# A change to a kernel

A Trainium2 kernel in raw Bass. Each change is traced through the code before it is run; then its result is given, and at the end why.

## The inputs

From the reference program:

~~~python
kernel_name = 'mk_conv_preact_d2_conv_nchw64_r2_425499'
~~~

The reference program's inputs, by name, type and shape:

~~~text
x: float32 [16, 32, 128, 128]
L0_conv_att_w1: float32 [17, 32]
L0_conv_bn_gamma: float32 [17]
L0_conv_bn_beta: float32 [17]
L0_conv_att_w2: float32 [4, 17]
L0_conv_weight: float32 [4, 32, 1, 3, 3]
L0_conv_conv1_w: float32 [32, 32]
L0_conv_conv1_b: float32 [32]
L1_conv_w_hidden: float32 [192, 32]
L1_conv_w_dw: float32 [192, 1, 3, 3]
L1_conv_norm_w: float32 [64]
L1_conv_norm_b: float32 [64]
L1_conv_w_out: float32 [32, 64]
~~~

## The kernel

This version passes the check below. Parts that the changes do not touch are left out, as marked.

~~~python
from contextlib import ExitStack
from itertools import islice
import numpy as np
import concourse.bass as bass
from concourse import mybir
EPS = 1e-5
TEMPERATURE = 30.0
X_SCALE = 256.0
TINY = 1e-30
TABLES = {"tables": (("identity", 128), ("inverse", 128), ("w_out", 64)),
          "weights": (("quarter_mean", 128), ("tap_group", 32), ("w1", 128), ("w2", 4), ("dyn_w", 12), ("conv1", 32),
                      ("bias_row", 96), ("gamma", 1), ("beta", 1), ("hidden_qk", 32), ("dw_qk", 9), ("hidden_v", 32),
                      ("dw_v", 9), ("norm_w", 1), ("norm_b", 1))}
def constants():
    p = np.arange(128)
    same_channel = (p[:, None] % 32 == p[None, :] % 32).astype(np.float32)
    out = {"identity": np.eye(128, dtype=np.float32), "quarter_mean": same_channel / 4}
    group = np.zeros((128, 32), np.float32)
    for g in range(3):
        group[32 * g:32 * g + 32, g] = 1
    out["tap_group"] = group
    support = np.zeros((4, 130, 128), np.float32)
# ... lines 23 to 43 left out
    out["inverse"] = np.tile(both, (2, 1)).astype(np.float32)
    return out
def build(nc, t, out):
    f32, f16 = mybir.dt.float32, mybir.dt.float16
    ALU, ACT, X_AXIS = mybir.AluOpType, mybir.ActivationFunctionType, mybir.AxisListType.X
    x = t["x"]
    NB, C, H, W = x.shape
    PIX = H * W
    Q = 4
    QPIX = PIX // Q
    NCH = QPIX // 512
    WP = W + 2
    HALF = H // 2 + 2
    WIN = 100
    LAST = 2 * NB - 1
    def dram(name, shape, dt):
        return nc.dram_tensor(name, shape, dt, kind="Internal").ap()
# ... lines 61 to 63 left out
    with ctx:
        def sb(name, cols, dt=f32, rows=128):
            return ctx.enter_context(nc.sbuf_tensor(name, [rows, cols], dt))[:, :]
        banks = [ctx.enter_context(nc.psum_tensor(f"bank{i}", [128, 512], f32))[:, :] for i in range(8)]
        def semaphore(name):
            return ctx.enter_context(nc.semaphore(name))
        def positive(value):
            return not isinstance(value, int) or value > 0
        s_small_in = semaphore("small_in")
        s_support_in = [semaphore(f"support_in{s}") for s in range(2)]
        s_x3_mid_in = [semaphore(f"x3_mid_in{s}") for s in range(2)]
        s_x3_left_in = [semaphore(f"x3_left_in{s}") for s in range(2)]
        s_xr_in = semaphore("xr_in")
        s_x2_out = [semaphore(f"x2_out{s}") for s in range(2)]
        s_xn_out = semaphore("xn_out")
        s_transforms_in = semaphore("transforms_in")
        s_xs_in = [semaphore(f"xs_in{s}") for s in range(2)]
        s_res_in = semaphore("res_in")
        s_out_stored = semaphore("out_stored")
        s_x3_zero = [semaphore(f"x3_zero{s}") for s in range(2)]
        s_pads_zero = semaphore("pads_zero")
        s_pool_consts = semaphore("pool_consts")
        s_win_room = semaphore("win_room")
        s_hwin_zero = semaphore("hwin_zero")
        s_prep = semaphore("prep")
        s_prep_qk = semaphore("prep_qk")
        s_prep_v = semaphore("prep_v")
        s_qk_t = semaphore("qk_t")
        s_v_t = semaphore("v_t")
        s_hidden_hi = semaphore("hidden_hi")
        s_v_hi = semaphore("v_hi")
        s_low_parts = semaphore("low_parts")
        s_taps_mm = semaphore("taps_mm")
        s_taps = semaphore("taps")
        s_g_mm = semaphore("g_mm")
        s_g_ready = semaphore("g_ready")
        s_st = {k: semaphore(f"st{k}") for k in (1, 2)}
        s_mv = {k: semaphore(f"mv{k}") for k in (1, 2)}
        s_mean_mm = {k: semaphore(f"mean_mm{k}") for k in (1, 2)}
        s_dev = {k: semaphore(f"dev{k}") for k in (1, 2)}
        s_varq = {k: semaphore(f"varq{k}") for k in (1, 2)}
        s_var_mm = {k: semaphore(f"var_mm{k}") for k in (1, 2)}
        s_ve = {k: semaphore(f"ve{k}") for k in (1, 2)}
        s_rstd = {k: semaphore(f"rstd{k}") for k in (1, 2)}
        s_shift1 = semaphore("shift1")
        s_quarter_xn = semaphore("quarter_xn")
        s_pooled_mm = semaphore("pooled_mm")
        s_pooled = semaphore("pooled")
        s_hid_mm = semaphore("hid_mm")
        s_hid = semaphore("hid")
        s_hid_relu = semaphore("hid_relu")
        s_logit_mm = semaphore("logit_mm")
        s_neg_max = semaphore("neg_max")
        s_neg_max_t = semaphore("neg_max_t")
        s_gate_exp = semaphore("gate_exp")
        s_gate_den = semaphore("gate_den")
        s_gate = semaphore("gate")
        s_chan_scale = semaphore("chan_scale")
        s_exps = semaphore("exps")
        s_exp_inv = semaphore("exp_inv")
        s_att = semaphore("att")
        s_att_mm = semaphore("att_mm")
        s_att_all = semaphore("att_all")
        s_agg = semaphore("agg")
        s_mean_w = semaphore("mean_w")
        s_corr_mm = semaphore("corr_mm")
        s_conv_w = semaphore("conv_w")
        s_edges = semaphore("edges")
        s_right_act = semaphore("right_act")
        s_right_dve = semaphore("right_dve")
        s_conv_mm = semaphore("conv_mm")
        s_x2_ready = semaphore("x2_ready")
        s_scale2 = semaphore("scale2")
        s_shift2 = semaphore("shift2")
        s_xh_ready = semaphore("xh_ready")
        s_x2n_ready = semaphore("x2n_ready")
        s_xl_ready = semaphore("xl_ready")
        s_win_ready = semaphore("win_ready")
        s_hidden_mm = semaphore("hidden_mm")
        s_h_ready = semaphore("h_ready")
        s_q_mm = semaphore("q_mm")
        s_q_copied = semaphore("q_copied")
        s_k_mm = semaphore("k_mm")
        s_prod_ready = semaphore("prod_ready")
        s_inverse_mm = semaphore("inverse_mm")
        s_y_ready = semaphore("y_ready")
        s_part_sums = semaphore("part_sums")
        s_sums = semaphore("sums")
        s_neg_mu = semaphore("neg_mu")
        s_y_centred = semaphore("y_centred")
        s_squared = semaphore("squared")
        s_sq_sums = semaphore("sq_sums")
        s_var_eps = semaphore("var_eps")
        s_root = semaphore("root")
        s_y_norm = semaphore("y_norm")
        s_turned = semaphore("turned")
        s_t_copied = semaphore("t_copied")
        s_v_mm = semaphore("v_mm")
        s_gated = semaphore("gated")
        s_project_mm = semaphore("project_mm")
        s_res_done = semaphore("res_done")
        def at(ap, offset, *dims):
            return bass.AP(tensor=ap.tensor, offset=ap.offset + offset, ap=[ap.ap[0]] + [list(d) for d in dims])
        v_banks = [banks[3], banks[5], banks[7]]
# ... lines 168 to 170 left out
        WORDS = 53200
        arena = sb("arena", WORDS)
        top = [0]
        def take(cols, dt=f32):
            words = cols if dt == f32 else (cols + 1) // 2
            a = arena[:, top[0]:top[0] + words]
            top[0] += words
            assert top[0] <= WORDS, top[0]
            return a if dt == f32 else a.bitcast(dt)
        def take_tables(name):
            pack, first = take(t[name].shape[1]), 0
            for n, cols in TABLES[name]:
                small[n] = pack[:, first:first + cols]
                first += cols
            return pack
        small = {}
        packs = {"tables": take_tables("tables")}
        ident = small["identity"]
        hidden_w = take(128, f16)
        v_w = take(9 * 64, f16)
        dw_t = take(128)
        powers = take(8)
        tiny = {n: take(c) for n, c in (("v_scale", 1), ("v_shift", 1), ("part_sums", 64), ("neg_mu", 64),
                                        ("sq_sums", 16), ("var_eps", 16), ("rstd", 16))}
        phases = top[0]
        x3 = [take((H + 2) * W) for _ in range(2)]
        xr = take(QPIX)
# ... lines 198 to 215 left out
        Y = take(64 * 64)
# ... lines 217 to 219 left out
        tap_rows = arena[:, phases + 4608:phases + 4736]
        G_q = take(64 * 64)
        G_k = take(64 * 128)
        squares = take(1024)
        q_sb = [take(512) for _ in range(2)]
        prod = [take(1024) for _ in range(2)]
        xs = [take(HALF * WP, f16) for _ in range(2)]
# ... lines 227 to 231 left out
        def right_shift(s, i):
            first, rows = (1 + 16 * i) * W, 16
            return (at(x3[s][0:32, :], first + 1, [W, rows], [1, W - 1]), at(x3[s][32:64, :], first, [W, rows], [1, W - 1]))
        def slots(engine, slot):
            def batch(b):
                return (b, b // 2, b % 2) if 0 <= b < NB else None
            for b in range(-1, 2):
                slot(batch(b - 2), batch(b - 1), batch(b), batch(b + 1))
            with engine.Fori(1, NB // 2 - 1) as pair:
                for odd in range(2):
                    slot((2 * pair + odd - 2, pair - 1, odd), (2 * pair + odd - 1, pair + odd - 1, 1 - odd),
                         (2 * pair + odd, pair, odd), (2 * pair + odd + 1, pair + odd, 1 - odd))
            for b in range(NB - 2, NB + 2):
                slot(batch(b - 2), batch(b - 1), batch(b), batch(b + 1))
        @block.sync
        def _(sp):
            def load_middle(b, n, s):
                sp.dma_start(x3[s][32:64, W:W + PIX], x[b].rearrange("c h w -> c (h w)")).then_inc(s_x3_mid_in[s], 16)
            def load_left(b, n, s):
                sp.dma_start(x3[s][64:96, W:W + PIX - 1], x[b].rearrange("c h w -> c (h w)")[:, 1:PIX]).then_inc(s_x3_left_in[s], 16)
            def store_xn(b):
                sp.wait_ge(s_xl_ready, 4 * (b + 1))
                for part, buf in ((0, xh), (1, xl)):
                    for q in range(Q):
                        sp.dma_start(xn_d[b, part, :, 1 + q * (H // Q):1 + (q + 1) * (H // Q), :].rearrange("c h w -> c (h w)"),
                                     buf[32 * q:32 * q + 32, :]).then_inc(s_xn_out, 16)
            def load_xr(b):
                flat = x[b].rearrange("c h w -> c (h w)")
                for q in range(Q):
                    sp.dma_start(xr[32 * q:32 * q + 32, :], flat[:, q * QPIX:(q + 1) * QPIX]).then_inc(s_xr_in, 16)
            def load_transforms():
                for buf, name in ((spectra, "spectra"), (row_mask, "row_mask"), (tap_rows, "tap_rows")):
                    rows, cols = t[name].shape
                    sp.dma_start(buf[0:rows, 0:cols], t[name]).then_inc(s_transforms_in, 16)
            def load_xs(b, half):
                for g in range(4):
                    src = xn_d[b, g % 2, :, half * (H // 2):half * (H // 2) + HALF, :].rearrange("c h w -> c (h w)")
                    sp.dma_start(xs[half][32 * g:32 * g + 32, :], src).then_inc(s_xs_in[half], 16)
            def load_first_half():
                sp.wait_ge(s_x2_out[0], 64 * NB // 2)
                sp.wait_ge(s_xn_out, 128 * (NB - 1) + 32)
                load_xs(0, 0)
# ... lines 274 to 308 left out
            def image_rows(base, b, half, jr, s):
                first = (half * 8 + 2 * s + jr) * 8 * W
                return base[b, :, half * (PIX // 2):(half + 1) * (PIX // 2)].rearrange(
                    "c (l r) -> c l r", l=2)[:, :, first - half * (PIX // 2):first - half * (PIX // 2) + 8 * W]
            def load_res(b, half):
                for jr in range(2):
                    for s in range(2):
                        p0 = 64 * jr + 32 * s
                        sp.dma_start(res[p0:p0 + 32, :].rearrange("p (l r) -> p l r", l=2),
                                     image_rows(x2_d, b, half, jr, s)).then_inc(s_res_in, 16)
            def store_res(b, half):
                for jr in range(2):
                    for s in range(2):
                        p0 = 64 * jr + 32 * s
                        sp.dma_start(image_rows(out.rearrange("b c h w -> b c (h w)"), b, half, jr, s),
                                     res[p0:p0 + 32, :].rearrange("p (l r) -> p l r", l=2)).then_inc(s_out_stored, 16)
# ... lines 325 to 328 left out
            def unit_dma(u, prev, here, nxt):
                sp.wait_ge(s_v_mm, 8 * u)
                if nxt is not None:
                    load_xs(*nxt)
                sp.wait_ge(s_res_done, 4 * u)
                store_res(*prev)
                sp.wait_ge(s_out_stored, 64 * u)
                if here is not None:
                    load_res(*here)
# ... lines 338 to 344 left out
        def _(pool):
# ... lines 346 to 351 left out
            def clear(s):
                for i, row in enumerate((0, H + 1)):
                    pool.memset(x3[s][0:96, row * W:row * W + W], 0.0).then_inc(s_x3_zero[s], 1)
                    pool.wait_ge(s_x3_zero[s], i + 1)
                pool.memset(at(x3[s][0:32, :], W, [W, H]), 0.0).then_inc(s_x3_zero[s], 1)
                pool.wait_ge(s_x3_zero[s], 3)
                pool.memset(x3[s][96:128, :], 0.0).then_inc(s_x3_zero[s], 1)
                pool.wait_ge(s_x3_zero[s], 4)
            clear(0)
            def root(b, k):
                pool.wait_ge(s_ve[k], b + 1)
                pool.tensor_tensor(tiny[f"rstd{k}"], tiny[f"ve{k}"], powers[:, 0:1], ALU.pow).then_inc(s_rstd[k], 1)
                pool.wait_ge(s_rstd[k], b + 1)
            def slot_roots(older, prev, here, after):
                if prev is not None:
                    root(prev[0], 2)
                if after is not None:
                    root(after[0], 1)
                    if prev is None and here is None:
                        clear(1)
                elif here is not None:
                    pool.wait_ge(s_x2_ready, NCH * (NB - 1))
                    pool.memset(hwin[96:128, 0:64 * 128], 0.0).then_inc(s_hwin_zero, 1)
                    pool.wait_ge(s_hwin_zero, 1)
            slots(pool, slot_roots)
            pool.wait_ge(s_xl_ready, 4 * NB)
            for s in range(2):
                pool.memset(win[s][:, 16 * WIN:1632].bitcast(f32), 0.0).then_inc(s_win_room, 1)
            pool.wait_ge(s_win_room, 2)
            def roots(u):
                for p in range(8):
                    pool.wait_ge(s_var_eps, 8 * u + p + 1)
                    slot = slice(8 * (p % 2), 8 * (p % 2) + 8)
                    pool.tensor_tensor(tiny["rstd"][:, slot], tiny["var_eps"][:, slot], powers, ALU.pow).then_inc(s_root, 1)
                    pool.wait_ge(s_root, 8 * u + p + 1)
            with pool.Fori(0, 2 * NB) as u:
                roots(u)
        @block.tensor
        def _(pe):
# ... lines 391 to 394 left out
            pe.transpose(banks[6][:, 0:128], prep_qk, ident)
            pe.transpose(banks[6][0:9, 128:256], tiny["dw_qk_s"], ident).then_inc(s_qk_t, 1)
            pe.wait_ge(s_prep_v, 1)
            for tap in range(9):
# ... lines 399 to 472 left out
            def hidden_group(u, g, ring):
# ... lines 474 to 477 left out
                if positive(32 * u + g + 1 - ring):
                    pe.wait_ge(s_h_ready, 32 * u + g + 1 - ring)
                w = win[g // 4 % 2]
                for i in range(4):
                    first = (4 * (g % 4) + i) * WIN
                    mm = pe.matmul(banks[g % ring][:, 128 * i:128 * i + 128], w[:, first:first + 128], hidden_w,
                                   start=True, stop=True)
                mm.then_inc(s_hidden_mm, 1)
            def v_chunk(u, half, k, jr, groups, between, before_last=None):
                chunk = 2 * k + jr
                if chunk == 0:
                    pe.wait_ge(s_prod_ready, 16 * u + 14)
                if chunk in (1, 2):
                    pe.wait_ge(s_y_ready, 8 * (u + 1) - 2 + chunk)
                if chunk > 2:
                    pe.wait_ge(s_gated, 8 * u + chunk - 2)
                for tap in range(9):
                    if tap == 8 and before_last is not None:
                        before_last()
                    dy, dx = tap // 3, tap % 3
                    for s in range(2):
                        row = 8 * (2 * s + jr) + dy
                        mm = pe.matmul(v_banks[chunk % 3][64 * s:64 * s + 64, :], v_w[:, 64 * tap:64 * tap + 64],
                                       at(xs[half], row * WP + 32 * k + dx, [32 * WP, 2], [WP, 8], [1, 32]),
                                       start=tap == 0, stop=tap == 8)
                    if (tap + 1) * groups // 9 > tap * groups // 9:
                        between()
                mm.then_inc(s_v_mm, 1)
            def turn(u, k, jr):
                pe.wait_ge(s_y_norm, 8 * u + 2 * k + jr + 1)
                if k + jr > 0:
                    pe.wait_ge(s_t_copied, 8 * u + 2 * k + jr)
                for i in range(4):
                    tr = pe.transpose(t_bank[:, 128 * i:128 * i + 128],
                                      at(Y, 8 * k + 4 * jr + i, [32, 128]), ident)
                tr.then_inc(s_turned, 1)
            def project(u, k):
                if k > 0:
                    pe.wait_ge(s_res_done, 4 * u + k)
                for jr in range(2):
                    pe.wait_ge(s_gated, 8 * u + 2 * k + jr + 1)
                    mm = pe.matmul(f_bank[64 * jr:64 * jr + 64, :], small["w_out"], gated[jr], start=True, stop=True)
                mm.then_inc(s_project_mm, 1)
            def front(u, half, tail):
                groups = iter(range(32 if u is not None else 0))
                def hidden(n=1):
                    for g in islice(groups, n):
                        hidden_group(u, g, 4 if tail is None else 3)
                if tail is None:
                    hidden(32)
                    return
                v_half = 1 - half
                hidden(3)
                v_chunk(tail, v_half, 0, 1, 9, hidden)
                turn(tail, 0, 0)
                v_chunk(tail, v_half, 1, 0, 4, hidden)
                turn(tail, 0, 1)
                hidden(1)
                for k in range(1, 4):
                    v_chunk(tail, v_half, k, 1, 3, hidden)
                    project(tail, k - 1)
                    turn(tail, k, 0)
                    if k < 3:
                        v_chunk(tail, v_half, k + 1, 0, 3, hidden)
                    if k < 3 or u is None:
                        turn(tail, k, 1)
            def spectral(u, half, tail):
                def q_octet(m):
                    if positive(8 * u + m - 1):
                        pe.wait_ge(s_q_copied, 8 * u + m - 1)
                    for pair in range(4):
                        for par in range(2):
                            ch = 8 * m + 2 * pair + par
                            mm = pe.matmul(banks[m % 2][64 * par:64 * par + 64, 128 * pair:128 * pair + 128],
                                           G_q[:, 64 * ch:64 * ch + 64], hwin[:, 128 * ch:128 * ch + 128], start=True, stop=True)
                    mm.then_inc(s_q_mm, 1)
                def k_quad(n, octet=None):
                    if positive(16 * u + n - 2):
                        pe.wait_ge(s_prod_ready, 16 * u + n - 2)
                    if n == 1 and tail is not None:
                        pe.wait_ge(s_gated, 8 * u - 1)
                    if n == 2 and tail is not None:
                        pe.wait_ge(s_t_copied, 8 * u)
                    for pair in range(2):
                        for part in range(2):
                            if octet is not None and pair == 1 and part == 1:
                                inverse_inputs(octet)
                            for par in range(2):
                                ch = 4 * n + 2 * pair + par
                                mm = pe.matmul(k_banks[n % 3][64 * par:64 * par + 64, 256 * part + 128 * pair:256 * part + 128 * pair + 128],
                                               G_k[0:WIN, 128 * ch + 64 * part:128 * ch + 64 * part + 64],
                                               hwin[0:WIN, 128 * (64 + ch):128 * (64 + ch) + 128], start=True, stop=True)
                    mm.then_inc(s_k_mm, 1)
                def inverse_inputs(m):
                    pe.wait_ge(s_prod_ready, 16 * u + 2 * m + 2)
                    if m % 2 == 0 and positive(8 * u + m):
                        pe.wait_ge(s_y_ready, 8 * u + m)
                    if m == 0 and tail is not None:
                        pe.wait_ge(s_gated, 8 * u)
                def inverse_octet(m):
                    for part in range(2):
                        for par in range(2):
                            for lam in range(2):
                                mm = pe.matmul(i_banks[par][64 * lam:64 * lam + 64, 256 * (m % 2):256 * (m % 2) + 256],
                                               small["inverse"][64 * par:64 * par + 64, 64 * part:64 * part + 64],
                                               at(prod[m % 2][64 * par:64 * par + 64, :], 256 * part + 64 * lam, [512, 2], [128, 2], [1, 64]),
                                               start=part == 0, stop=part == 1)
                    mm.then_inc(s_inverse_mm, 1)
                pe.wait_ge(s_h_ready, 32 * (u + 1))
                q_octet(0)
                if tail is not None:
                    turn(tail, 3, 1)
                for m in range(8):
                    if m < 7:
                        q_octet(m + 1)
                    if m == 0:
                        k_quad(0)
                    else:
                        k_quad(2 * m, m - 1)
                        inverse_octet(m - 1)
                    k_quad(2 * m + 1)
                    if m == 0 and tail is not None:
                        project(tail, 3)
                v_chunk(u, half, 0, 0, 0, None, lambda: inverse_inputs(7))
                inverse_octet(7)
# ... lines 603 to 614 left out
        def _(act):
# ... lines 616 to 622 left out
            def evacuate(here, k):
                b, n, s = here
                if k % 2 == 0 and positive(4 * (b - 2) + k // 2 + 1):
                    act.wait_ge(s_xl_ready, 4 * (b - 2) + k // 2 + 1)
                act.wait_ge(s_conv_mm, NCH * b + k + 1)
                act.activation(x2[s][:, 512 * k:512 * k + 512], banks[k % 4], ACT.Copy).then_inc(s_x2_ready, 1)
            SHIFTED_BY_ACT = {2: (3, 4), 3: (5, 6), 5: (7,)}
            def norm(prev, i):
                if prev is not None:
                    b, n, s = prev
                    act.wait_ge(s_shift2, b + 1)
                    act.wait_ge(s_x2_out[s], 64 * (n + 1))
                    piece = x2[s][:, QPIX // 2 * i:QPIX // 2 * (i + 1)]
                    act.activation(piece, piece, ACT.Identity, bias=tiny["shift2"], scale=tiny["scale2"]).then_inc(s_x2n_ready, 1)
            def high(prev, i):
                if prev is not None:
                    b, n, s = prev
                    rows = slice(16 * i, 16 * i + 16)
                    act.wait_ge(s_x2n_ready, 2 * b + 1 + i)
                    act.wait_ge(s_xn_out, 128 * b + 32)
                    act.activation(xh.rearrange("p (h w) -> p h w", w=WP)[:, rows, 1:W + 1],
                                   x2[s].rearrange("p (h w) -> p h w", w=W)[:, rows, :], ACT.Copy).then_inc(s_xh_ready, 1)
            def shift_right(after, i):
                if after is not None:
                    b, n, s = after
                    act.wait_ge(s_x3_mid_in[s], 16 * (n + 1))
                    dst, src = right_shift(s, i)
                    act.activation(dst, src, ACT.Copy).then_inc(s_right_act, 1)
# ... lines 651 to 671 left out
            for i in range(24):
                act.wait_ge(s_g_mm, i + 1)
                dst = k_rows[:, :, 8 * i:8 * i + 8] if i < 16 else q_rows[:, :, 8 * i - 128:8 * i - 120]
                act.activation(dst, banks[i % 4].rearrange("p (m c) -> p c m", m=8), ACT.Copy).then_inc(s_g_ready, 1)
            act.wait_ge(s_hwin_zero, 1)
            h_rows = hwin.rearrange("p (c j) -> p c j", j=128)
            Y_out = Y.rearrange("p (s c j) -> p c s j", s=2, j=32)
            Y_sq = Y.rearrange("p (s c j) -> p s c j", s=2, j=32)
            def windows_out(u, g, ring):
                pr, k = g // 4, g % 4
                first = 64 * (pr // 4) + 32 * (pr // 2 % 2) + 8 * k + 4 * (pr % 2)
                act.wait_ge(s_hidden_mm, 32 * u + g + 1)
                act.activation(h_rows[0:WIN, :, first:first + 4],
                               banks[g % ring][0:WIN, :].rearrange("p (i c) -> p c i", i=4), ACT.Copy).then_inc(s_h_ready, 1)
            def square(u, p):
                act.wait_ge(s_y_centred, 8 * u + p + 1)
                if p > 1:
                    act.wait_ge(s_sq_sums, 8 * u + p - 1)
                act.activation(squares[:, 512 * (p % 2):512 * (p % 2) + 512].rearrange("p (s c j) -> p s c j", s=2, j=4),
                               Y_sq[:, :, :, 4 * p:4 * p + 4], ACT.Square).then_inc(s_squared, 1)
            def turned_out(u, k, jr):
                act.wait_ge(s_turned, 8 * u + 2 * k + jr + 1)
                if k > 0:
                    act.wait_ge(s_project_mm, 4 * u + k)
                for lam in range(2):
                    ins = act.activation(at(gated[jr], 256 * lam, [32, 8], [8, 4], [1, 8]),
                                         at(banks[4], 64 * lam, [8, 8], [128, 4], [1, 8]), ACT.Identity,
                                         bias=tiny["v_shift"], scale=tiny["v_scale"])
                ins.then_inc(s_t_copied, 1)
            def front(u, tail):
                groups = iter(range(32 if u is not None else 0))
                def some(n):
                    for g in islice(groups, n):
                        windows_out(u, g, 4 if tail is None else 3)
                if tail is None:
                    some(32)
                    return
                some(4)
                square(tail, 0)
                some(1)
                square(tail, 1)
                some(4)
                square(tail, 2)
                for p, groups_before in enumerate((3, 4, 4, 3, 3, 3, 3)):
                    some(groups_before)
                    turned_out(tail, p // 2, p % 2)
                    if p + 3 < 8:
                        square(tail, p + 3)
                if u is None:
                    turned_out(tail, 3, 1)
            def spectral(u, tail):
                if tail is not None:
                    turned_out(tail, 3, 1)
                for m in range(8):
                    act.wait_ge(s_q_mm, 8 * u + m + 1)
                    if positive(16 * u + 2 * m - 2):
                        act.wait_ge(s_prod_ready, 16 * u + 2 * m - 2)
                    act.activation(q_sb[m % 2], banks[m % 2], ACT.Copy).then_inc(s_q_copied, 1)
                    if m % 2 == 1 and m >= 3:
                        inverse_out(u, m // 2 - 1)
                inverse_out(u, 3)
            def inverse_out(u, e):
                act.wait_ge(s_inverse_mm, 8 * u + 2 * e + 2)
                for par in range(2):
                    act.activation(Y_out[:, 16 * e + par:16 * e + 16:2, :, :],
                                   i_banks[par].rearrange("p (c s j) -> p c s j", s=2, j=32), ACT.Copy).then_inc(s_y_ready, 1)
# ... lines 738 to 748 left out
        def _(dve):
            T = tiny
# ... lines 751 to 778 left out
            dve.wait_ge(s_prep, 15)
            dve.tensor_scalar(T["dw_v_n"], small["dw_v"], T["d_inv"], None, ALU.mult).then_inc(s_prep, 1)
            dve.wait_ge(s_prep, 16)
            for tap in range(9):
                for g in range(4):
                    ins = dve.tensor_scalar(prep_v[:, 128 * tap + 32 * g:128 * tap + 32 * g + 32], small["hidden_v"],
                                            T["v_inv"], T["dw_v_n"][:, tap:tap + 1], ALU.mult, ALU.mult)
            ins.then_inc(s_prep_v, 1)
            dve.tensor_scalar(T["v_back"], T["v_max"], T["d_max"], 1 / X_SCALE, ALU.mult, ALU.mult).then_inc(s_prep, 1)
            dve.wait_ge(s_prep, 17)
            dve.tensor_scalar(T["v_scale"], small["norm_w"], T["v_back"], None, ALU.mult)
            dve.tensor_scalar(T["v_shift"], small["norm_b"], T["v_back"], None, ALU.mult)
            dve.wait_ge(s_hidden_hi, 1)
            dve.tensor_tensor(hidden_w[64:128, :], banks[6][64:128, 0:128], hidden_w[64:128, :], ALU.subtract)
            dve.wait_ge(s_v_hi, 1)
            dve.tensor_tensor(v_w[64:128, 0:512], banks[7][64:128, :], v_w[64:128, 0:512], ALU.subtract)
            dve.tensor_tensor(v_w[64:128, 512:576], banks[0][64:128, 0:64], v_w[64:128, 512:576], ALU.subtract).then_inc(s_low_parts, 1)
            stats_bank, corr_bank, norm_bank = banks[4], banks[5], banks[6]
            def aggregate(b, k, stats):
                dve.wait_ge(s_st[k], NCH * (b + 1))
                dve.memset(T[f"dev{k}"], 0.0)
                dve.bn_aggr(T[f"mv{k}"], stats).then_inc(s_mv[k], 1)
            def quarter_variance(b, k, bank):
                dve.wait_ge(s_mv[k], b + 1)
                dve.wait_ge(s_mean_mm[k], b + 1)
                dve.tensor_copy(T[f"mean{k}"], bank[:, 0:1])
                dve.tensor_tensor(T[f"dev{k}"], T[f"mv{k}"][:, 0:1], bank[:, 0:1], ALU.subtract).then_inc(s_dev[k], 1)
                dve.wait_ge(s_dev[k], b + 1)
                dve.scalar_tensor_tensor(T[f"varq{k}"], T[f"dev{k}"], T[f"dev{k}"], T[f"mv{k}"][:, 1:2], ALU.mult,
                                         ALU.add).then_inc(s_varq[k], 1)
            def variance_eps(b, k, bank):
                dve.wait_ge(s_var_mm[k], b + 1)
                dve.tensor_scalar(T[f"ve{k}"], bank[:, 1:2], EPS, None, ALU.add).then_inc(s_ve[k], 1)
            def first_stats(after, chunks):
                if after is not None:
                    b = after[0]
                    dve.wait_ge(s_xr_in, 64 * (b + 1))
                    for k in chunks:
                        dve.bn_stats(st1[:, 6 * k:6 * k + 6], xr[:, 512 * k:512 * k + 512]).then_inc(s_st[1], 1)
            def second_stats(here, k):
                if here is not None:
                    b, n, s = here
                    dve.wait_ge(s_x2_ready, NCH * b + k + 1)
                    dve.bn_stats(st2[:, 6 * k:6 * k + 6], x2[s][:, 512 * k:512 * k + 512]).then_inc(s_st[2], 1)
            def low(older, i):
                if older is not None:
                    b, n, s = older
                    dve.wait_ge(s_xh_ready, 2 * b + 1 + i // 2)
                    rows = slice(8 * i, 8 * i + 8)
                    padded = lambda a: a.rearrange("p (h w) -> p h w", w=WP)[:, rows, 1:W + 1]
                    dve.tensor_tensor(padded(xl), x2[s].rearrange("p (h w) -> p h w", w=W)[:, rows, :], padded(xh),
                                      ALU.subtract).then_inc(s_xl_ready, 1)
            def shift_right(after, i):
                if after is not None:
                    b, n, s = after
                    dve.wait_ge(s_x3_mid_in[s], 16 * (n + 1))
                    dst, src = right_shift(s, i)
                    dve.tensor_copy(dst, src).then_inc(s_right_dve, 1)
# ... lines 837 to 906 left out
            def weights(b, n, s):
# ... lines 908 to 918 left out
                for dy in range(3):
                    dve.tensor_scalar(conv_w[s][0:96, 32 * dy:32 * dy + 32], small["conv1"][0:96, :], agg[:, dy:dy + 1],
                                      T["chan_scale"][0:96, :], ALU.mult, ALU.mult)
                dve.tensor_scalar(mean_w, small["tap_group"], T["mean1"], -1.0, ALU.mult, ALU.mult).then_inc(s_mean_w, 1)
            def rows_and_edges(b, n, s):
                dve.wait_ge(s_x3_left_in[s], 16 * (n + 1))
                dve.memset(at(x3[s][64:96, :], 2 * W - 1, [W, H]), 0.0).then_inc(s_edges, 1)
                dve.wait_ge(s_corr_mm, b + 1)
                middle = conv_w[s][32:64, 32:64]
                dve.tensor_tensor(middle, middle, ident[32:64, 32:64], ALU.add)
                dve.tensor_copy(conv_w[s][96:128, :], corr_bank[96:128, 0:96]).then_inc(s_conv_w, 1)
            slots(dve, slot)
            Y4 = Y.rearrange("p (s c j) -> p s c j", s=2, j=32)
            sq4 = [squares[:, 512 * i:512 * i + 512].rearrange("p (s c j) -> p s c j", s=2, j=4) for i in range(2)]
            by_chan = lambda a: a.rearrange("p s c j -> p s j c")
            over = lambda a: a.rearrange("p (s j) -> p s j", s=2).unsqueeze(2).broadcast_to([128, 2, 64, 4])
            pair = lambda a: a.rearrange("p (s j) -> p s j", s=2)
            def window(u, half, r, b=None):
                if positive(32 * u + 4 * (r - 1)):
                    dve.wait_ge(s_hidden_mm, 32 * u + 4 * (r - 1))
                if r == 0:
                    dve.wait_ge(s_xs_in[half], 64 * (b + 1))
                dve.tensor_copy(win[r % 2][:, 0:16 * WIN].rearrange("p (j y x) -> p j y x", y=10, x=10),
                                     at(xs[half], 8 * r * WP, [8, 16], [WP, 10], [1, 10])).then_inc(s_win_ready, 1)
            def channel_sums(u, i):
                dve.wait_ge(s_y_ready, 8 * u + 2 * i + 2)
                part = T["neg_mu"] if i == 0 else T["part_sums"]
                dve.tensor_reduce(pair(part), by_chan(Y4[:, :, 16 * i:16 * i + 16, :]), X_AXIS, ALU.add).then_inc(s_part_sums, 1)
                dve.wait_ge(s_part_sums, 4 * u + i + 1)
                if i > 0:
                    dve.tensor_tensor(T["neg_mu"], T["neg_mu"], T["part_sums"], ALU.add).then_inc(s_sums, 1)
                    dve.wait_ge(s_sums, 3 * u + i)
            def negative_mean(u):
                channel_sums(u, 3)
                dve.tensor_scalar(T["neg_mu"], T["neg_mu"], -1.0 / 64, None, ALU.mult).then_inc(s_neg_mu, 1)
                dve.wait_ge(s_neg_mu, u + 1)
            def centre(u, p):
                piece = Y4[:, :, :, 4 * p:4 * p + 4]
                neg_mu = pair(T["neg_mu"])[:, :, 4 * p:4 * p + 4].unsqueeze(2).broadcast_to([128, 2, 64, 4])
                dve.tensor_tensor(piece, piece, neg_mu, ALU.add).then_inc(s_y_centred, 1)
            def variance(u, p):
                dve.wait_ge(s_squared, 8 * u + p + 1)
                slot = slice(8 * (p % 2), 8 * (p % 2) + 8)
                dve.tensor_reduce(pair(T["sq_sums"][:, slot]), by_chan(sq4[p % 2]), X_AXIS, ALU.add).then_inc(s_sq_sums, 1)
                dve.wait_ge(s_sq_sums, 8 * u + p + 1)
                dve.tensor_scalar(T["var_eps"][:, slot], T["sq_sums"][:, slot], 1.0 / 64, EPS, ALU.mult, ALU.add).then_inc(s_var_eps, 1)
            def scale(u, p):
                piece = Y4[:, :, :, 4 * p:4 * p + 4]
                dve.wait_ge(s_root, 8 * u + p + 1)
                dve.wait_ge(s_y_centred, 8 * u + p + 1)
                slot = slice(8 * (p % 2), 8 * (p % 2) + 8)
                dve.tensor_tensor(piece, piece, over(T["rstd"][:, slot]), ALU.mult).then_inc(s_y_norm, 1)
            def gate(u, k, jr):
                dve.wait_ge(s_t_copied, 8 * u + 2 * k + jr + 1)
                dve.wait_ge(s_v_mm, 8 * u + 2 * k + jr + 1)
                dve.tensor_tensor(gated[jr], gated[jr], v_banks[(2 * k + jr) % 3], ALU.mult).then_inc(s_gated, 1)
            def residual(u, k):
                dve.wait_ge(s_project_mm, 4 * u + k + 1)
                if k == 0:
                    dve.wait_ge(s_res_in, 64 * (u + 1))
                piece = at(res, 32 * k, [1024, 2], [W, 8], [1, 32])
                dve.tensor_tensor(piece, banks[6].rearrange("p (l r w) -> p l r w", l=2, r=8), piece, ALU.add).then_inc(s_res_done, 1)
            def front(u, half, tail):
                rows = iter(range(2, 8) if u is not None else ())
                def windows(n=1):
                    for r in islice(rows, n):
                        window(u, half, r)
                if tail is None:
                    windows(6)
                    return
                negative_mean(tail)
                centre(tail, 0)
                centre(tail, 1)
                windows()
                variance(tail, 0)
                centre(tail, 2)
                windows()
                variance(tail, 1)
                scale(tail, 0)
                for p in range(8):
                    if p + 3 < 8:
                        centre(tail, p + 3)
                    if p + 2 < 8:
                        variance(tail, p + 2)
                    if p + 1 < 8:
                        scale(tail, p + 1)
                    if p in (0, 1, 2, 4):
                        windows()
                    if p < 7 or u is None:
                        gate(tail, p // 2, p % 2)
                    if p in (2, 4, 6):
                        residual(tail, p // 2 - 1)
            def spectral(u, tail, nxt):
                if tail is not None:
                    gate(tail, 3, 1)
                for n in range(16):
                    m, second = n // 2, n % 2
                    dve.wait_ge(s_q_copied, 8 * u + m + 1)
                    dve.wait_ge(s_k_mm, 16 * u + n + 1)
                    if positive(8 * u + m - 1):
                        dve.wait_ge(s_inverse_mm, 8 * u + m - 1)
                    parts = lambda a: a.rearrange("p (part x) -> p part x", part=2)
                    dve.tensor_tensor(parts(prod[m % 2][:, 512 * second:512 * second + 512]), parts(k_banks[n % 3]),
                                      q_sb[m % 2][:, 256 * second:256 * second + 256].unsqueeze(1).broadcast_to([128, 2, 256]),
                                      ALU.mult).then_inc(s_prod_ready, 1)
                    if n == 1 and tail is not None:
                        residual(tail, 3)
                    if nxt is not None and n in (8, 11):
                        window(nxt[0], nxt[1], (n - 8) // 3, nxt[2])
                    if n in (6, 10, 14):
                        channel_sums(u, (n - 6) // 4)
            dve.wait_ge(s_win_room, 2)
            window(0, 0, 0, 0)
            window(0, 0, 1, 0)
# ... lines 1033 to 1043 left out
def kernel(**inputs):
# ... lines 1045 to 1047 left out
    def padded(v, rows):
        return np.pad(v, ((0, rows - v.shape[0]), (0, 0)))
    def column(v):
        return v.reshape(-1, 1)
    hidden, dw = a["L1_conv_w_hidden"], a["L1_conv_w_dw"].reshape(192, 9)
# ... lines 1053 to 1057 left out
    arrays = {
# ... lines 1059 to 1062 left out
        "conv1": np.tile(a["L0_conv_conv1_w"].T, (3, 1)),
# ... lines 1064 to 1067 left out
        "hidden_v": np.tile(hidden[128:], (2, 1)), "dw_v": np.tile(dw[128:], (2, 1)),
        "norm_w": np.tile(column(a["L1_conv_norm_w"]), (2, 1)), "norm_b": np.tile(column(a["L1_conv_norm_b"]), (2, 1)),
# ... lines 1070 to 1076 left out
    t = {n: nc.dram_tensor(f"{n}_in", v.shape, mybir.dt.from_np(v.dtype), kind="ExternalInput").ap() for n, v in arrays.items()}
    out = nc.dram_tensor("out", a["x"].shape, mybir.dt.float32, kind="ExternalOutput").ap()
# ... lines 1079 to 1082 left out
~~~

## The check

Each version is built for the chip and then run in the instruction-level simulator with its race detector on. The run must end, and the outputs must be finite and agree with the reference within bounds. A version can fail by a data race, a semaphore race, a deadlock, NaN or inf, wrong values, a read of memory that it has not written, or a refusal by the build. The simulator fills memory that was never written with NaN and refuses most reads of bytes that still belong to an earlier tile. The race detector takes semaphore waits and drains, with what follows from them, as order. Queue order serves between TensorE's matmuls and transposes, except in the row-tile case below; on another engine it does not order a compute instruction's write after an earlier compute instruction's read, whatever the distance. It also counts as data races, when nothing orders them, two engines on one PSUM bank and 32-partition quadrant, reads included; two matmuls from different row tiles of one tiling mode into one bank and quadrant; and two Pool instructions in which different Q7 cores both read or both write the same 16 partitions, the cores being counted from each operand's start partition. A wait on an engine's compute instruction covers its earlier compute instructions. Most reads of SBUF or PSUM bytes last written under another tensor's name are refused, padding included.

## Change 1, to the kernel above

~~~diff
--- before.py
+++ after.py
@@ -147,13 +147,8 @@
         s_prod_ready = semaphore("prod_ready")
         s_inverse_mm = semaphore("inverse_mm")
         s_y_ready = semaphore("y_ready")
-        s_part_sums = semaphore("part_sums")
-        s_sums = semaphore("sums")
-        s_neg_mu = semaphore("neg_mu")
+        s_pixel_stats = semaphore("pixel_stats")
         s_y_centred = semaphore("y_centred")
-        s_squared = semaphore("squared")
-        s_sq_sums = semaphore("sq_sums")
-        s_var_eps = semaphore("var_eps")
         s_root = semaphore("root")
         s_y_norm = semaphore("y_norm")
         s_turned = semaphore("turned")
@@ -190,8 +185,7 @@
         v_w = take(9 * 64, f16)
         dw_t = take(128)
         powers = take(8)
-        tiny = {n: take(c) for n, c in (("v_scale", 1), ("v_shift", 1), ("part_sums", 64), ("neg_mu", 64),
-                                        ("sq_sums", 16), ("var_eps", 16), ("rstd", 16))}
+        tiny = {n: take(c) for n, c in (("v_scale", 1), ("v_shift", 1), ("pixel_stats", 48), ("rstd", 16))}
         phases = top[0]
         x3 = [take((H + 2) * W) for _ in range(2)]
         xr = take(QPIX)
@@ -220,7 +214,6 @@
         tap_rows = arena[:, phases + 4608:phases + 4736]
         G_q = take(64 * 64)
         G_k = take(64 * 128)
-        squares = take(1024)
         q_sb = [take(512) for _ in range(2)]
         prod = [take(1024) for _ in range(2)]
         xs = [take(HALF * WP, f16) for _ in range(2)]
@@ -380,9 +373,9 @@
             pool.wait_ge(s_win_room, 2)
             def roots(u):
                 for p in range(8):
-                    pool.wait_ge(s_var_eps, 8 * u + p + 1)
-                    slot = slice(8 * (p % 2), 8 * (p % 2) + 8)
-                    pool.tensor_tensor(tiny["rstd"][:, slot], tiny["var_eps"][:, slot], powers, ALU.pow).then_inc(s_root, 1)
+                    pool.wait_ge(s_pixel_stats, 8 * u + p + 1)
+                    pool.tensor_scalar(tiny["rstd"][:, 8 * (p % 2):8 * (p % 2) + 8], at(tiny["pixel_stats"], 24 * (p % 2) + 2, [3, 8]),
+                                       64 * EPS, -0.5, ALU.add, ALU.pow).then_inc(s_root, 1)
                     pool.wait_ge(s_root, 8 * u + p + 1)
             with pool.Fori(0, 2 * NB) as u:
                 roots(u)
@@ -480,8 +473,9 @@
                 w = win[g // 4 % 2]
                 for i in range(4):
                     first = (4 * (g % 4) + i) * WIN
-                    mm = pe.matmul(banks[g % ring][:, 128 * i:128 * i + 128], w[:, first:first + 128], hidden_w,
-                                   start=True, stop=True)
+                    for low, high in ((0, 64), (64, WIN)):
+                        mm = pe.matmul(banks[g % ring][low:high, 128 * i:128 * i + 128], w[:, first + low:first + high], hidden_w,
+                                       start=True, stop=True)
                 mm.then_inc(s_hidden_mm, 1)
             def v_chunk(u, half, k, jr, groups, between, before_last=None):
                 chunk = 2 * k + jr
@@ -527,18 +521,14 @@
                     hidden(32)
                     return
                 v_half = 1 - half
-                hidden(3)
-                v_chunk(tail, v_half, 0, 1, 9, hidden)
-                turn(tail, 0, 0)
-                v_chunk(tail, v_half, 1, 0, 4, hidden)
-                turn(tail, 0, 1)
-                hidden(1)
-                for k in range(1, 4):
-                    v_chunk(tail, v_half, k, 1, 3, hidden)
-                    project(tail, k - 1)
+                hidden(2)
+                for k in range(4):
+                    v_chunk(tail, v_half, k, 1, (4, 5, 4, 3)[k], hidden)
+                    if k > 0:
+                        project(tail, k - 1)
                     turn(tail, k, 0)
                     if k < 3:
-                        v_chunk(tail, v_half, k + 1, 0, 3, hidden)
+                        v_chunk(tail, v_half, k + 1, 0, (5, 5, 4)[k], hidden)
                     if k < 3 or u is None:
                         turn(tail, k, 1)
             def spectral(u, half, tail):
@@ -676,19 +666,12 @@
             act.wait_ge(s_hwin_zero, 1)
             h_rows = hwin.rearrange("p (c j) -> p c j", j=128)
             Y_out = Y.rearrange("p (s c j) -> p c s j", s=2, j=32)
-            Y_sq = Y.rearrange("p (s c j) -> p s c j", s=2, j=32)
             def windows_out(u, g, ring):
                 pr, k = g // 4, g % 4
                 first = 64 * (pr // 4) + 32 * (pr // 2 % 2) + 8 * k + 4 * (pr % 2)
                 act.wait_ge(s_hidden_mm, 32 * u + g + 1)
                 act.activation(h_rows[0:WIN, :, first:first + 4],
                                banks[g % ring][0:WIN, :].rearrange("p (i c) -> p c i", i=4), ACT.Copy).then_inc(s_h_ready, 1)
-            def square(u, p):
-                act.wait_ge(s_y_centred, 8 * u + p + 1)
-                if p > 1:
-                    act.wait_ge(s_sq_sums, 8 * u + p - 1)
-                act.activation(squares[:, 512 * (p % 2):512 * (p % 2) + 512].rearrange("p (s c j) -> p s c j", s=2, j=4),
-                               Y_sq[:, :, :, 4 * p:4 * p + 4], ACT.Square).then_inc(s_squared, 1)
             def turned_out(u, k, jr):
                 act.wait_ge(s_turned, 8 * u + 2 * k + jr + 1)
                 if k > 0:
@@ -706,17 +689,9 @@
                 if tail is None:
                     some(32)
                     return
-                some(4)
-                square(tail, 0)
-                some(1)
-                square(tail, 1)
-                some(4)
-                square(tail, 2)
-                for p, groups_before in enumerate((3, 4, 4, 3, 3, 3, 3)):
+                for p, groups_before in enumerate((6, 5, 5, 5, 4, 4, 3)):
                     some(groups_before)
                     turned_out(tail, p // 2, p % 2)
-                    if p + 3 < 8:
-                        square(tail, p + 3)
                 if u is None:
                     turned_out(tail, 3, 1)
             def spectral(u, tail):
@@ -786,7 +761,7 @@
             ins.then_inc(s_prep_v, 1)
             dve.tensor_scalar(T["v_back"], T["v_max"], T["d_max"], 1 / X_SCALE, ALU.mult, ALU.mult).then_inc(s_prep, 1)
             dve.wait_ge(s_prep, 17)
-            dve.tensor_scalar(T["v_scale"], small["norm_w"], T["v_back"], None, ALU.mult)
+            dve.tensor_scalar(T["v_scale"], small["norm_w"], T["v_back"], 8.0, ALU.mult, ALU.mult)
             dve.tensor_scalar(T["v_shift"], small["norm_b"], T["v_back"], None, ALU.mult)
             dve.wait_ge(s_hidden_hi, 1)
             dve.tensor_tensor(hidden_w[64:128, :], banks[6][64:128, 0:128], hidden_w[64:128, :], ALU.subtract)
@@ -929,10 +904,7 @@
                 dve.tensor_copy(conv_w[s][96:128, :], corr_bank[96:128, 0:96]).then_inc(s_conv_w, 1)
             slots(dve, slot)
             Y4 = Y.rearrange("p (s c j) -> p s c j", s=2, j=32)
-            sq4 = [squares[:, 512 * i:512 * i + 512].rearrange("p (s c j) -> p s c j", s=2, j=4) for i in range(2)]
-            by_chan = lambda a: a.rearrange("p s c j -> p s j c")
             over = lambda a: a.rearrange("p (s j) -> p s j", s=2).unsqueeze(2).broadcast_to([128, 2, 64, 4])
-            pair = lambda a: a.rearrange("p (s j) -> p s j", s=2)
             def window(u, half, r, b=None):
                 if positive(32 * u + 4 * (r - 1)):
                     dve.wait_ge(s_hidden_mm, 32 * u + 4 * (r - 1))
@@ -940,28 +912,19 @@
                     dve.wait_ge(s_xs_in[half], 64 * (b + 1))
                 dve.tensor_copy(win[r % 2][:, 0:16 * WIN].rearrange("p (j y x) -> p j y x", y=10, x=10),
                                      at(xs[half], 8 * r * WP, [8, 16], [WP, 10], [1, 10])).then_inc(s_win_ready, 1)
-            def channel_sums(u, i):
-                dve.wait_ge(s_y_ready, 8 * u + 2 * i + 2)
-                part = T["neg_mu"] if i == 0 else T["part_sums"]
-                dve.tensor_reduce(pair(part), by_chan(Y4[:, :, 16 * i:16 * i + 16, :]), X_AXIS, ALU.add).then_inc(s_part_sums, 1)
-                dve.wait_ge(s_part_sums, 4 * u + i + 1)
-                if i > 0:
-                    dve.tensor_tensor(T["neg_mu"], T["neg_mu"], T["part_sums"], ALU.add).then_inc(s_sums, 1)
-                    dve.wait_ge(s_sums, 3 * u + i)
-            def negative_mean(u):
-                channel_sums(u, 3)
-                dve.tensor_scalar(T["neg_mu"], T["neg_mu"], -1.0 / 64, None, ALU.mult).then_inc(s_neg_mu, 1)
-                dve.wait_ge(s_neg_mu, u + 1)
+            def pixel_stats(u, p):
+                if p == 0:
+                    dve.wait_ge(s_y_ready, 8 * (u + 1))
+                for s in range(2):
+                    for j in range(0, 4, 2):
+                        first = 24 * (p % 2) + 12 * s + 3 * j
+                        ins = dve.bn_stats(T["pixel_stats"][:, first:first + 6], at(Y, 2048 * s + 4 * p + j, [32, 64], [1, 2]))
+                ins.then_inc(s_pixel_stats, 1)
             def centre(u, p):
+                dve.wait_ge(s_pixel_stats, 8 * u + p + 1)
                 piece = Y4[:, :, :, 4 * p:4 * p + 4]
-                neg_mu = pair(T["neg_mu"])[:, :, 4 * p:4 * p + 4].unsqueeze(2).broadcast_to([128, 2, 64, 4])
-                dve.tensor_tensor(piece, piece, neg_mu, ALU.add).then_inc(s_y_centred, 1)
-            def variance(u, p):
-                dve.wait_ge(s_squared, 8 * u + p + 1)
-                slot = slice(8 * (p % 2), 8 * (p % 2) + 8)
-                dve.tensor_reduce(pair(T["sq_sums"][:, slot]), by_chan(sq4[p % 2]), X_AXIS, ALU.add).then_inc(s_sq_sums, 1)
-                dve.wait_ge(s_sq_sums, 8 * u + p + 1)
-                dve.tensor_scalar(T["var_eps"][:, slot], T["sq_sums"][:, slot], 1.0 / 64, EPS, ALU.mult, ALU.add).then_inc(s_var_eps, 1)
+                mean = at(T["pixel_stats"], 24 * (p % 2) + 1, [12, 2], [0, 64], [3, 4])
+                dve.tensor_tensor(piece, piece, mean, ALU.subtract).then_inc(s_y_centred, 1)
             def scale(u, p):
                 piece = Y4[:, :, :, 4 * p:4 * p + 4]
                 dve.wait_ge(s_root, 8 * u + p + 1)
@@ -986,28 +949,24 @@
                 if tail is None:
                     windows(6)
                     return
-                negative_mean(tail)
-                centre(tail, 0)
-                centre(tail, 1)
-                windows()
-                variance(tail, 0)
-                centre(tail, 2)
-                windows()
-                variance(tail, 1)
-                scale(tail, 0)
+                for p in range(2):
+                    pixel_stats(tail, p)
+                    centre(tail, p)
+                    scale(tail, p)
+                    if p == 0:
+                        windows()
                 for p in range(8):
-                    if p + 3 < 8:
-                        centre(tail, p + 3)
-                    if p + 2 < 8:
-                        variance(tail, p + 2)
-                    if p + 1 < 8:
-                        scale(tail, p + 1)
-                    if p in (0, 1, 2, 4):
-                        windows()
+                    if p < 6:
+                        pixel_stats(tail, p + 2)
                     if p < 7 or u is None:
                         gate(tail, p // 2, p % 2)
+                    if p < 6:
+                        centre(tail, p + 2)
                     if p in (2, 4, 6):
                         residual(tail, p // 2 - 1)
+                    if p < 6:
+                        scale(tail, p + 2)
+                    windows()
             def spectral(u, tail, nxt):
                 if tail is not None:
                     gate(tail, 3, 1)
@@ -1025,8 +984,6 @@
                         residual(tail, 3)
                     if nxt is not None and n in (8, 11):
                         window(nxt[0], nxt[1], (n - 8) // 3, nxt[2])
-                    if n in (6, 10, 14):
-                        channel_sums(u, (n - 6) // 4)
             dve.wait_ge(s_win_room, 2)
             window(0, 0, 0, 0)
             window(0, 0, 1, 0)
~~~

### Trace

1. The hunks in order.
- Semaphores: `s_part_sums`, `s_sums`, `s_neg_mu`, `s_squared`, `s_sq_sums` and `s_var_eps` go; `s_pixel_stats` comes.
- `tiny`: `part_sums` 64, `neg_mu` 64, `sq_sums` 16 and `var_eps` 16 go; `pixel_stats` 48 comes.
- Arena: `squares` (1024 words) goes, so `q_sb`, `prod` and `xs` move down.
- Pool `roots`: `tensor_scalar` add then pow on a stepped view of `pixel_stats`.
- PE `hidden_group`: each matmul is split into output rows 0:64 and 64:100.
- PE `front`: new hidden counts.
- ACT: `square` is removed, new counts in `front`.
- DVE prep: `v_scale` is multiplied by 8.
- DVE: `channel_sums`, `negative_mean` and `variance` go; `pixel_stats` comes; `centre` subtracts; `front` is reordered; `spectral` loses its channel sums.

2. Arithmetic. `at(Y, 2048 * s + 4 * p + j, [32, 64], [1, 2])` streams 64 channels of two neighbouring pixels, so even stream elements are pixel j and odd ones pixel j+1. The six outputs are taken as (count, mean, count times variance) for the even and then the odd elements. `first = 24 * (p % 2) + 12 * s + 3 * j` gives 0, 6, 12, 18 for slot 0 and 24 to 42 for slot 1: disjoint, ending at 48. Pool reads offset 2, step 3, count 8: words 2, 5, ..., 23, which is s-major then j, as `over` expects. (M2 + 64 EPS)^-0.5 is one eighth of (var + EPS)^-0.5, and `8.0` in `v_scale` restores it. `v_shift` is not scaled by rstd, so it stays. The mean view `[12, 2], [0, 64], [3, 4]` from word 1 has the shape of `piece`. The Trainium skill does not give the statistics layout; the values agree if it is the even/odd one.

3. Legality. The Pool operand is in SBUF. The mean view has three free dimensions, as many as the old broadcast. Both inputs of `centre` start at partition 0. `bn_stats` sees 128 elements, below the 512 of the passing calls. Pool already does pow as `tensor_tensor`; whether `tensor_scalar` takes it there is not stated, and it stays a small doubt.

4. Split hidden matmul. K is 128 rows, and the outputs are partitions 0:64 and 64:100. `v_chunk` already writes at 0 and 64 with 128 contraction rows, so these are column tiles of one row range, in different quadrants. Does anything read rows 100 to 127 of the bank? `windows_out` reads `banks[g % ring][0:WIN, :]`, rows 0:100, all written. The last window reads to 1500 + 100 = 1600, inside the copied columns. `start=True` on each clears quadrants 0-1 or 2-3 only, and nothing accumulates there. The increment sits on the last matmul, which finishes last.

5. Counts. PE cumulative groups before each turn: 2+4=6, 11, 16, 21, 25, 29, 32. ACT: 6, 11, 16, 21, 25, 29, 32. They agree, and all 32 groups are used. DVE rows 2..7: one in the first loop, then p=0..4, six in all.

6. Deadlock in the first trips. DVE: stats 0, centre 0, scale 0, window 2 (needs 4 groups). PE issues groups 0 to 5 with windows 0 and 1, which the previous `spectral` made, and ACT drains six before its first turn, so window 2 goes. Stats, centre, scale 1 follow. At p=0, gate 0 needs turn (0,0), which needs only y_norm 1. Window 3 needs 8 groups; chunk 2 issues 6..10, where 8..10 need window 2. At p=1, gate 1 needs turn (0,1) after 11 groups, still window 2, and y_norm 2. Window 4 needs 12 groups; chunk 3 waits gated 1 and issues 11..15 with window 3.

7. Middle and last trips. p=2: gate 2 needs `project` 0 (gated 2, given at p=1) and turn (1,0) (y_norm 3, given at p=0). Residual 0 and window 5 (16 groups) follow. p=3: gate 3 comes after chunk 4 (gated 2), groups 16..20; group 20 needs window 5, there from p=2. Window 6 needs 20. p=4: chunk 5 (gated 3), groups 21..24; 24 needs window 6. `project` 1 needs res_done 1 and gated 4, both given. Window 7 needs 24. p=5: chunk 6, groups 25..28; 28 needs window 7, present. p=6: chunk 7 needs gated 5, `project` 2 needs res_done 2 (p=4) and gated 6 (p=5). No cycle. With `u` None no hidden groups exist, and gate 7 has its own turn (3,1).

8. `pixel_stats` slot reuse. Can stats p+2 overwrite the slot while centre p reads it? Queue order is no help for a write after a read on DVE. But `scale(p)` comes before it and holds `dve.wait_ge(s_y_centred, 8 * u + p + 1)` and `dve.wait_ge(s_root, 8 * u + p + 1)`: both the DVE reader and the Pool reader are finished. At the next unit, stats 0 follows scale 6, so the same waits serve.

9. `rstd` reuse. Pool root p overwrites what scale p-2 reads. It waits on `s_pixel_stats` 8u+p+1, which stats p raises after scale p-2 in the DVE queue. A wait on an engine's compute instruction covers its earlier compute instructions, so scale p-2 has completed.

10. Y. Stats 0 waits `s_y_ready` 8(u+1), all ACT writes. Later p read their own columns. `centre` waits for its stats, which covers reads before its in-place write; `scale` waits for centre. The next unit's `inverse_out` on ACT comes after `turned_out(tail, 3, 1)`, which waits for the last turn, which waited for y_norm 8.

11. Removed waits. DVE's y_ready waits in `spectral` guarded only sums: product writes keep `s_inverse_mm`, and windows keep `s_hidden_mm`. The first turn into bank 4 waits y_norm, a later DVE increment than all products. Group 2 now falls inside chunk 1; chunk 1 has its own y_ready wait. Part of `hidden_group` is left out, but its waits are untouched. `gated` rewritten at k=0: PE's turn comes after the earlier `project(3)`, and ACT waits for that turn.

12. Layout. Space only shrinks. Could the move of `xs` and others by 1024 words land on live phase-one buffers? With H = W = 128, `x3` takes 33280 words and `xr` 4096. If the unprinted take is `hwin` (16384) first, `squares` began at 32768 and `xs[0]` at 36864, already in the tail of `xr`; it now starts at 35840, still in `xr`. `xr` of the last image has been read before the `s_xn_out` 128(NB-1)+32 wait, since that wait follows later DVE work. Later takes move toward buffers freed earlier, if `x2` precedes `xh`. Lines 198 to 215 and 227 to 231 are left out, so this rests on that order.

13. Weighing. The counts, slot reuse and scaling all close. The riskiest new access is the rewrite of a `pixel_stats` slot, closed by the two waits in `scale`. Left over are the stats layout, Pool pow with an immediate and the unseen overlay order. The forecast is a pass.

Verdict before the run: it passes the check (chance of passing: 80 in 100).

### Result

The version was refused by the build.

~~~text
AssertionError: tensor_scalar on nc.gpsimd: op0=add and op1=pow must each be one of bypass, add, subtract, mult, max, min, is_equal, is_gt, is_ge, is_le, is_lt, the Pool engine's TENSOR_SCALAR op set (neuron-cc: NCC_IXCG966 "Instruction engine check failed (Pool)"; a bit-vector op pair is a Vector-engine-only form there, NCC_IBIR766). not_equal and the bit-vector ops run on nc.vector.tensor_scalar; divide, pow, mod and abs_max on neither engine's tensor_scalar
  line 1036, in kernel: build(nc, t, out)
  line 337, in build: @block.gpsimd
  line 381, in _: roots(u)
  line 377, in roots: pool.tensor_scalar(tiny["rstd"][:, 8 * (p % 2):8 * (p % 2) + 8], at(tiny["pixel_stats"], 24 * (p % 2) + 2, [3, 8]),
~~~

## Trying a fix

The message refuses `tensor_scalar` on `nc.gpsimd` with `op0=add`, `op1=pow`: its list for Pool holds add but not pow, and says pow runs on neither engine's `tensor_scalar`. Step 3 left this as a small doubt. The line is the changed one in `roots`; the passing version used `tensor_tensor` with `powers`, as `root` still does. A repair can keep the addition of `64 * EPS` and raise the sum through `tensor_tensor`. Two Pool instructions do that: an add into a 16-word `var_eps`, then pow. The second reads what the first wrote, so a semaphore wait belongs between them. Adding on DVE would need another pass and handshake there. No other printed `tensor_scalar` takes pow.

~~~diff
--- before.py
+++ after.py
@@ -149,4 +149,5 @@
         s_y_ready = semaphore("y_ready")
         s_pixel_stats = semaphore("pixel_stats")
+        s_var_eps = semaphore("var_eps")
         s_y_centred = semaphore("y_centred")
         s_root = semaphore("root")
@@ -186,5 +187,5 @@
         dw_t = take(128)
         powers = take(8)
-        tiny = {n: take(c) for n, c in (("v_scale", 1), ("v_shift", 1), ("pixel_stats", 48), ("rstd", 16))}
+        tiny = {n: take(c) for n, c in (("v_scale", 1), ("v_shift", 1), ("pixel_stats", 48), ("var_eps", 16), ("rstd", 16))}
         phases = top[0]
         x3 = [take((H + 2) * W) for _ in range(2)]
@@ -375,6 +376,9 @@
                 for p in range(8):
                     pool.wait_ge(s_pixel_stats, 8 * u + p + 1)
-                    pool.tensor_scalar(tiny["rstd"][:, 8 * (p % 2):8 * (p % 2) + 8], at(tiny["pixel_stats"], 24 * (p % 2) + 2, [3, 8]),
-                                       64 * EPS, -0.5, ALU.add, ALU.pow).then_inc(s_root, 1)
+                    slot = slice(8 * (p % 2), 8 * (p % 2) + 8)
+                    pool.tensor_scalar(tiny["var_eps"][:, slot], at(tiny["pixel_stats"], 24 * (p % 2) + 2, [3, 8]),
+                                       64 * EPS, None, ALU.add).then_inc(s_var_eps, 1)
+                    pool.wait_ge(s_var_eps, 8 * u + p + 1)
+                    pool.tensor_tensor(tiny["rstd"][:, slot], tiny["var_eps"][:, slot], powers, ALU.pow).then_inc(s_root, 1)
                     pool.wait_ge(s_root, 8 * u + p + 1)
             with pool.Fori(0, 2 * NB) as u:
~~~

Add is in the list that the message prints, and pow returns to the accepted `tensor_tensor` form. `s_var_eps` rises once per `p`, matching `8 * u + p + 1`; the wait on `s_root` ends each pass before a slot is rewritten, and still covers the Pool read of `pixel_stats`. The small tiles take 82 words against 178 before the change. The statistics layout and the overlays on left-out lines, hidden by the refusal, remain the risk; a pass is likely. Chance of passing: 79 in 100.

The patched version passed the check.

The run confirms the cause and the whole patched version in the check; it was not run on a chip. The patch cures the fault. The statistics layout and the overlays on left-out lines, named as risks, raised no fault. It gives up the single fused Pool instruction and adds a wait that the write and read of `var_eps` need. The printed lines show no other place to mend.

## Why change 1 failed

Whether an operation is accepted depends on both the engine and the instruction form. The refusal's own list is the source of the rule: Pool's `tensor_scalar` may add, but may not raise to a power. The message adds that the Vector engine's `tensor_scalar` does not take `pow` either, so moving the same instruction to DVE would not have helped. Before the change, Pool took the exponent from the tensor `powers` through `tensor_tensor`, and that form protected these lines.

On a chip. The build refuses this version, so no program exists and nothing reaches a chip.

The trace in hindsight. Step 3 went wrong. It reached the deciding instruction and noted "Pool already does pow as `tensor_tensor`; whether `tensor_scalar` takes it there is not stated, and it stays a small doubt". It neither closed nor followed that doubt, and step 13 carried it to a forecast of a pass.

The printed code gave a warning. Each Pool pow printed before the change is a `tensor_tensor` whose exponent comes from `powers`. That does not prove a ban, but the change introduced the only Pool `tensor_scalar` in the printed lines, with an operation that nothing printed supports there.

The group counts of step 5 (6, 11, 16, 21, 25, 29, 32) recount correctly. The slot reuse argument of step 8 also holds. The patched version keeps the statistics layout and the factor of eight from step 2, and its values agree with the reference within the bounds of the check.

To carry over. When a change moves an operation to another instruction form or engine, check the operation against the set that the new form accepts on that engine; `pow` passing in one form says nothing about the other.
